# Scheduling of the item-projection trios within the first group: the tensor engine's products and the vector engine's bias adds regrouped by item piece

A Trainium2 kernel in raw Bass, reviewed for correctness before it was run.

## The reference

~~~python
import numpy as np
import jax
import jax.numpy as jnp
def _softmax(x, axis=-1):
    return jax.nn.softmax(x, axis=axis)
def _gelu(x):
    return jax.nn.gelu(x, approximate=True)
def _silu(x):
    return jax.nn.silu(x)
def _sigmoid(x):
    return jax.nn.sigmoid(x)
def _layernorm(x, axis=-1, eps=1e-05):
    m = jnp.mean(x, axis=axis, keepdims=True)
    v = jnp.var(x, axis=axis, keepdims=True)
    return (x - m) / jnp.sqrt(v + eps)
def _scatter_add(tgt, idx, src, axis=0):
    return tgt.at[idx].add(src)
def _segment_sum(src, seg, n):
    return jax.ops.segment_sum(src, seg, n)
kernel_name = 'mk_adj_preln_d1_adj_r2_bb32ed'
def setup_inputs(seed: int=0):
    np.random.seed(seed)
    _w = jnp.asarray
    def _rec_inputs():
        import jax
        import jax.numpy as jnp
        _gk = jax.random.key(seed)
        x = -8.776e-05 + 1 * jax.random.normal(jax.random.fold_in(_gk, 1), (10000, 128), jnp.float32)
        _a = jax.random.bernoulli(jax.random.fold_in(_gk, 2), 0.0016, (10000, 10000))
        _a = jnp.logical_or(_a, jnp.eye(10000, dtype=bool))
        _af = _a.astype(jnp.float32)
        _af = _af * jax.random.uniform(jax.random.fold_in(_gk, 3), (10000, 10000), jnp.float32, 0.05, 1)
        adj = _af
        return (x, adj)
    x, adj = _rec_inputs()
    def _L0_gnn_setup():
        import jax, jax.numpy as jnp
        import numpy as np
        N_USER = 10000
        N_ITEM = 10000
        HID = 128
        key = jax.random.key(seed)
        k1, k2, k3, k4, k5, k6, k7 = jax.random.split(key, 7)
        scale = 1.0 / np.sqrt(HID)
        return {'user_feat': jax.random.normal(k1, (N_USER, HID), dtype=jnp.float32), 'item_feat': jax.random.normal(k2, (N_ITEM, HID), dtype=jnp.float32), 'adj': jax.random.uniform(k3, (N_USER, N_ITEM), dtype=jnp.float32), 'W_item': jax.random.uniform(k4, (HID, HID), dtype=jnp.float32, minval=-scale, maxval=scale), 'b_item': jax.random.uniform(k5, (HID,), dtype=jnp.float32, minval=-scale, maxval=scale), 'W_user': jax.random.uniform(k6, (HID, HID), dtype=jnp.float32, minval=-scale, maxval=scale), 'b_user': jax.random.uniform(k7, (HID,), dtype=jnp.float32, minval=-scale, maxval=scale)}
    _L0_gnn_all = _L0_gnn_setup()
    _L0_gnn_in = {k: v for k, v in _L0_gnn_all.items() if k in ('item_feat', 'W_item', 'b_item', 'W_user', 'b_user')}
    del _L0_gnn_all
    return {'x': x, 'adj': adj, 'L0_gnn_item_feat': _L0_gnn_in['item_feat'], 'L0_gnn_W_item': _L0_gnn_in['W_item'], 'L0_gnn_b_item': _L0_gnn_in['b_item'], 'L0_gnn_W_user': _L0_gnn_in['W_user'], 'L0_gnn_b_user': _L0_gnn_in['b_user']}
def reference(x, adj, L0_gnn_item_feat, L0_gnn_W_item, L0_gnn_b_item, L0_gnn_W_user, L0_gnn_b_user):
    import jax
    import jax.numpy as jnp
    def _L0_gnn_ref(user_feat, item_feat, adj, W_item, b_item, W_user, b_user):
        import jax, jax.numpy as jnp
        import numpy as np
        N_USER = 10000
        N_ITEM = 10000
        HID = 128
        h = item_feat @ W_item.T + b_item
        b = user_feat @ W_user.T + b_user
        return jax.nn.relu(adj @ h + b)
    h = jnp.maximum(_layernorm(x, axis=-1), 0.0)
    x = x + _L0_gnn_ref(h, L0_gnn_item_feat, adj, L0_gnn_W_item, L0_gnn_b_item, L0_gnn_W_user, L0_gnn_b_user)
    return x
_drawn_inputs = setup_inputs
def setup_inputs(seed=0):
    import zlib
    import numpy as np
    out = dict(_drawn_inputs(seed))
    spreads = {}
    factors = {}
    for name, (base, spread) in spreads.items():
        noise = np.random.default_rng([zlib.crc32(name.encode()), seed]).standard_normal(out[name].shape)
        drawn = base * np.exp(spread * noise) if base else spread * noise
        out[name] = jnp.asarray(drawn.astype(out[name].dtype))
    for name, factor in factors.items():
        out[name] = (out[name] * factor).astype(out[name].dtype)
    return out
~~~

## The kernel before

This version passed the check below.

~~~python
from contextlib import ExitStack
import concourse.bass as bass
from concourse import mybir
P = 128
N_USER = 10000
N_ITEM = 10000
HID = 128
EPS = 1e-5
ACC_BANKS = 4
BANK_PITCH = 512
SLOT_W = ACC_BANKS * BANK_PITCH
BANK_W = 512
GROUP_W = ACC_BANKS * BANK_W
GROUPS = -(-N_USER // GROUP_W)
LAST_BANK_W = N_USER - (GROUPS * ACC_BANKS - 1) * BANK_W
BLOCK = 32
SLICES = HID // BLOCK
UNIT_BLOCKS = BANK_W // BLOCK
GROUP_BLOCKS = GROUP_W // BLOCK
WARM_BLOCKS = P // BLOCK
RING_GAP = 96
CHUNKS = N_ITEM // P
REM = N_ITEM - CHUNKS * P
A_SLOTS = 8
S_SLOTS = 4
ROWS_BLOCK = 32
REM_AFTER = 12
TRIO = 3
TRIOS = CHUNKS // TRIO
TRIO_W = TRIO * P
H_BANKS = 2
LEAD = 2
ITEM_SLOTS = 2
PIECE_TRIOS = 2
PIECES = TRIOS // PIECE_TRIOS
PIECE_W = PIECE_TRIOS * TRIO_W
PIECE_TILES = PIECE_TRIOS * TRIO
UNITS = ACC_BANKS
BODY = 12
H_REM_AT = 3 * BODY
REM_AT = H_REM_AT + 4
FREE = 1
SPLIT_TILES = 9
ROWS_AT = 5
PARTS = ACC_BANKS - 1
WARM_FIRST = 5
WARM_THEN = 8
assert 0 < LAST_BANK_W <= BANK_W <= BANK_PITCH and BANK_W % BLOCK == 0 and SLICES * BLOCK == P
assert CHUNKS % TRIO == 0 and PIECES * PIECE_TRIOS == TRIOS
assert REM < ROWS_BLOCK and ACC_BANKS * ROWS_BLOCK <= P
F32 = mybir.dt.float32
F32R = mybir.dt.float32r
ALU = mybir.AluOpType
ACT = mybir.ActivationFunctionType
AX_X = mybir.AxisListType.X
SUM_AT = 14
SUM_EVERY = 2
MEAN_AT = 23
CENTRE_AT = 26
SQUARE_AT = 29
SUM_SQUARES_AT = 30
EVERY = 5
VAR_AT = 48
EPS_AT = 51
SQRT_AT = 54
ROOT_AT = 55
NORM_AT = 57
USER_AT = 59
X_AT = 14
AHEAD = 2
def unit_at(c, at, every):
    k, rest = divmod(c - at, every)
    return k if rest == 0 and 0 <= k < UNITS else None
def bank_w(g, k):
    return LAST_BANK_W if g == GROUPS - 1 and k == ACC_BANKS - 1 else BANK_W
def blocks(g, k):
    return slice(k * UNIT_BLOCKS, k * UNIT_BLOCKS + -(-bank_w(g, k) // BLOCK))
def group_w(g):
    return sum(bank_w(g, k) for k in range(ACC_BANKS))
def graph_layer(nc, adj_tiles, adj_rem, ones_row, item_t, x_slices, x_t, mean_of, w_item_t, b_item_rows, w_user_t, b_user, out_t):
    with ExitStack() as ctx:
        def sb(name, shape, dt=F32):
            return ctx.enter_context(nc.sbuf_tensor(name, shape, dt))
        def sem(name):
            return ctx.enter_context(nc.semaphore(name))
        wi = sb("wi", [P, HID])
        wu = sb("wu", [P, HID])
        bi = sb("bi", [P, HID])
        sb("gap", [P, RING_GAP])
        hi_ring = sb("hi_ring", [P, S_SLOTS, SLOT_W], F32R)
        h_hi = sb("h_hi", [P, CHUNKS, HID], F32R)
        h_lo = sb("h_lo", [P, CHUNKS, HID], F32R)
        ring_at = nc.sbuf_base
        a_ring = sb("a_ring", [P, A_SLOTS, SLOT_W])
        lo_ring = nc.alloc_sbuf_tensor_at("lo_ring", [P, A_SLOTS, SLOT_W], F32R, offset=ring_at)
        a_rem = sb("a_rem", [P, BANK_W])
        h_rem = sb("h_rem", [P, HID])
        items = sb("items", [P, ITEM_SLOTS, PIECE_W])
        items_rem = sb("items_rem", [P, REM])
        h_full = sb("h_full", [P, H_BANKS, TRIO, HID])
        h_full_rem = sb("h_full_rem", [REM, HID])
        spread = sb("spread", [P, P])
        y = sb("y", [P, ACC_BANKS, BANK_W])
        rows = sb("rows", [P, GROUP_BLOCKS, BLOCK])
        normed_t = sb("normed_t", [P, UNIT_BLOCKS, BLOCK])
        squares = normed_t
        stat = sb("stat", [P, 5, GROUP_BLOCKS])
        sums, var, std, inv, root = (stat[:, i, :] for i in range(5))
        banks = [[ctx.enter_context(nc.psum_tensor(f"acc{half}{k}", [P, 512], F32)) for k in range(ACC_BANKS)] for half in range(2)]
        h_banks, h_rem_bank, warm_bank = banks[1][2:4], banks[1][1], banks[1][0]
        def acc_of(g):
            return banks[g % 2]
        def means_of(g):
            return banks[(g + 1) % 2][0][:, 0:GROUP_BLOCKS]
        def variances_of(g):
            return banks[(g + 1) % 2][0][:, GROUP_BLOCKS:2 * GROUP_BLOCKS]
        bias_loaded = sem("bias_loaded")
        w_item_loaded = sem("w_item_loaded")
        user_loaded = sem("user_loaded")
        item_loaded = [sem(f"item_loaded{i}") for i in range(ITEM_SLOTS)]
        item_first_loaded = sem("item_first_loaded")
        item_rem_loaded = sem("item_rem_loaded")
        a_loaded = [sem(f"a_loaded{s}") for s in range(A_SLOTS)]
        part_hi = sem("part_hi")
        part_lo = sem("part_lo")
        rem_loaded = sem("rem_loaded")
        ones_loaded = sem("ones_loaded")
        rows_loaded = [sem(f"rows_loaded{k}") for k in range(UNITS)]
        warm_set = sem("warm_set")
        spread_loaded = sem("spread_loaded")
        h_done = sem("h_done")
        h_summed = sem("h_summed")
        h_hi_set = sem("h_hi_set")
        h_lo_set = sem("h_lo_set")
        h_rem_done = sem("h_rem_done")
        h_rem_summed = sem("h_rem_summed")
        rem_set = sem("rem_set")
        hi_written = sem("hi_written")
        lo_written = sem("lo_written")
        chunk_used = [sem(f"chunk_used{s}") for s in range(S_SLOTS)]
        acc_done = sem("acc_done")
        y_ready = [sem(f"y_ready{k}") for k in range(ACC_BANKS)]
        stored = sem("stored")
        last_stored = sem("last_stored")
        rem_used = sem("rem_used")
        chain = sem("chain")
        summed = sem("summed")
        mean_ready = sem("mean_ready")
        centred_ready = sem("centred_ready")
        squares_ready = sem("squares_ready")
        squares_summed = sem("squares_summed")
        variance_done = sem("variance_done")
        var_ready = sem("var_ready")
        std_ready = sem("std_ready")
        root_ready = sem("root_ready")
        normed_ready = sem("normed_ready")
        normed_t_ready = sem("normed_t_ready")
        user_done = sem("user_done")
        x_loaded = sem("x_loaded")
        block = ctx.enter_context(nc.Block())
        @block.sync
        def _(sp):
            def load_piece(piece):
                slot = piece % ITEM_SLOTS
                if piece >= ITEM_SLOTS:
                    sp.wait_ge(h_done, PIECE_TRIOS * (piece - ITEM_SLOTS + 1))
                sp.dma_start(items[:, slot, :], item_t[:, piece * PIECE_W:(piece + 1) * PIECE_W]).then_inc(item_loaded[slot], 16)
            def load_tile(g, c):
                n = g * CHUNKS + c
                s, old = n % A_SLOTS, n - A_SLOTS
                if old >= 0:
                    sp.wait_ge(chunk_used[old % S_SLOTS], old // S_SLOTS + 1)
                sp.dma_start(a_ring[:, s, 0:group_w(g)], adj_tiles[n, :, 0:group_w(g)]).then_inc(a_loaded[s], 16)
            def load_rem(g):
                if g > 0:
                    sp.wait_ge(rem_used, g)
                for k in range(ACC_BANKS):
                    row = k * ROWS_BLOCK
                    sp.dma_start(a_rem[row:row + REM, 0:bank_w(g, k)], adj_rem[g * ACC_BANKS + k, :, 0:bank_w(g, k)]).then_inc(rem_loaded, 16)
            def store(k):
                sp.wait_ge(y_ready[k], GROUPS)
                sp.dma_start(out_t[GROUPS - 1, :, k, 0:bank_w(GROUPS - 1, k)], y[:, k, 0:bank_w(GROUPS - 1, k)]).then_inc(last_stored, 16)
            sp.dma_start(items[:, 0, 0:TRIO_W], item_t[:, 0:TRIO_W]).then_inc(item_first_loaded, 16)
            load_tile(0, 0)
            sp.dma_start(items[:, 0, TRIO_W:PIECE_W], item_t[:, TRIO_W:PIECE_W]).then_inc(item_loaded[0], 16)
            load_tile(0, 1)
            load_tile(0, 2)
            load_piece(1)
            for c in range(3, A_SLOTS):
                load_tile(0, c)
            sp.dma_start(items_rem[:, :], item_t[:, CHUNKS * P:N_ITEM]).then_inc(item_rem_loaded, 16)
            sp.dma_start(wu[:, :], w_user_t).then_inc(user_loaded, 16)
            sp.dma_start(spread[:, :], mean_of).then_inc(spread_loaded, 16)
            for k in range(ACC_BANKS):
                row = k * ROWS_BLOCK + REM
                sp.dma_start(h_rem[row:row + 1, :], b_user).then_inc(user_loaded, 16)
                sp.dma_start(a_rem[row:row + 1, :], ones_row).then_inc(ones_loaded, 16)
            for g in range(GROUPS):
                for c in range(CHUNKS):
                    if c == REM_AFTER:
                        load_rem(g)
                    if g == 0 and c % PIECE_TILES == 0 and 1 <= c // PIECE_TILES < PIECES - 1:
                        load_piece(c // PIECE_TILES + 1)
                    if g > 0 or c >= A_SLOTS:
                        load_tile(g, c)
            for k in range(ACC_BANKS):
                store(k)
            sp.wait_ge(last_stored, 16 * ACC_BANKS)
        @block.gpsimd
        def _(pool):
            nc.gpsimd.memset(normed_t[:, 0:WARM_BLOCKS, :], 1.0).then_inc(warm_set, 1)
            def load_rows(g, k):
                pool.dma_start(rows[:, blocks(g, k), :], x_slices[g, :, blocks(g, k), :]).then_inc(rows_loaded[k], 16)
            def load_x(g, k):
                pool.dma_start(y[:, k, 0:bank_w(g, k)], x_t[g, :, k, 0:bank_w(g, k)]).then_inc(x_loaded, 16)
            for g in range(GROUPS):
                if g > 0:
                    for k in range(ACC_BANKS):
                        pool.wait_ge(y_ready[k], g)
                        pool.dma_start(out_t[g - 1, :, k, :], y[:, k, :]).then_inc(stored, 16)
                    pool.wait_ge(stored, g * (16 * ACC_BANKS))
                if g == 0:
                    for k in range(UNITS):
                        pool.wait_ge(hi_written, ROWS_AT + EVERY * k)
                        load_rows(0, k)
                for k in range(UNITS):
                    pool.wait_ge(hi_written, g * CHUNKS + X_AT + k * BODY)
                    load_x(g, k)
                if g + 1 < GROUPS:
                    for k in range(UNITS):
                        pool.wait_ge(normed_t_ready, g * UNITS + k + 1)
                        load_rows(g + 1, k)
        @block.scalar
        def _(act):
            act.dma_start(wi[:, :], w_item_t).then_inc(w_item_loaded, 16)
            act.dma_start(bi[:, :], b_item_rows).then_inc(bias_loaded, 16)
            def tile_there(g, c):
                n = g * CHUNKS + c
                act.wait_ge(a_loaded[n % A_SLOTS], (n // A_SLOTS + 1) * 16)
            def slot_free(g, c):
                n = g * CHUNKS + c
                if n >= S_SLOTS:
                    act.wait_ge(chunk_used[n % S_SLOTS], n // S_SLOTS)
            def round_hi(g, c):
                n, cols = g * CHUNKS + c, slice(0, group_w(g))
                tile_there(g, c)
                slot_free(g, c)
                nc.scalar.copy(hi_ring[:, n % S_SLOTS, cols], a_ring[:, n % A_SLOTS, cols]).then_inc(hi_written, 1)
            def round_part(c, k):
                s, r = c % A_SLOTS, c % S_SLOTS
                if k == 0:
                    tile_there(0, c)
                    slot_free(0, c)
                cols = slice(k * BANK_W, (k + 1) * BANK_W)
                nc.scalar.copy(hi_ring[:, r, cols], a_ring[:, s, cols]).then_inc(part_hi if k < PARTS else hi_written, 1)
            def h_round_hi(trio):
                act.wait_ge(h_summed, trio + 1)
                nc.scalar.copy(h_hi[:, trio * TRIO:(trio + 1) * TRIO, :], h_full[:, trio % H_BANKS, :, :]).then_inc(h_hi_set, 1)
            def h_rem_round():
                act.wait_ge(h_rem_summed, 1)
                for k in range(ACC_BANKS):
                    row = k * ROWS_BLOCK
                    nc.scalar.copy(h_rem[row:row + REM, :], h_full_rem[:, :]).then_inc(rem_set, 1)
            def square(g, k):
                u, b = g * UNITS + k, blocks(g, k)
                n = b.stop - b.start
                act.wait_ge(centred_ready, u + 1)
                if k > 0:
                    act.wait_ge(squares_summed, u)
                elif g > 0:
                    act.wait_ge(user_done, u)
                nc.scalar.activation(squares[:, 0:n, :], rows[:, b, :], ACT.Square).then_inc(squares_ready, 1)
            def root_of_var(g):
                act.wait_ge(var_ready, g + 1)
                nc.scalar.activation(std, var, ACT.Sqrt).then_inc(std_ready, 1)
            for g in range(GROUPS):
                for c in range(CHUNKS):
                    if g == 0 and c < SPLIT_TILES:
                        for part in range(ACC_BANKS):
                            if c == 0 and part == 0:
                                h_round_hi(0)
                            round_part(c, part)
                    else:
                        round_hi(g, c)
                    if g == 0 and c in (1, 4):
                        h_round_hi(1 if c == 1 else 2)
                    if g == 0 and c % TRIO == 0 and c >= 2 * TRIO and c // TRIO + 1 < TRIOS:
                        h_round_hi(c // TRIO + 1)
                    if g == 0 and c == REM_AT:
                        h_rem_round()
                    k = unit_at(c, SQUARE_AT, EVERY)
                    if k is not None:
                        square(g, k)
                    if c == SQRT_AT:
                        root_of_var(g)
        @block.vector
        def _(dve):
            def subtract_lo(g, c):
                n, cols = g * CHUNKS + c, slice(0, group_w(g))
                s, r = n % A_SLOTS, n % S_SLOTS
                dve.wait_ge(hi_written, n + 1)
                nc.vector.tensor_tensor(lo_ring[:, s, cols], a_ring[:, s, cols], hi_ring[:, r, cols], ALU.subtract).then_inc(lo_written, 1)
            def subtract_part(c, k):
                s, r = c % A_SLOTS, c % S_SLOTS
                if k < PARTS:
                    dve.wait_ge(part_hi, c * PARTS + k + 1)
                else:
                    dve.wait_ge(hi_written, c + 1)
                cols = slice(k * BANK_W, (k + 1) * BANK_W)
                nc.vector.tensor_tensor(lo_ring[:, s, cols], a_ring[:, s, cols], hi_ring[:, r, cols],
                                        ALU.subtract).then_inc(part_lo if k < PARTS else lo_written, 1)
            def h_add_bias(trio):
                dve.wait_ge(h_done, trio + 1)
                nc.vector.tensor_tensor(h_full[:, trio % H_BANKS, :, :],
                                        h_banks[trio % H_BANKS][:, 0:TRIO_W].rearrange("p (c d) -> p c d", d=HID),
                                        bi[:, :].unsqueeze(1).broadcast_to([P, TRIO, HID]), ALU.add).then_inc(h_summed, 1)
            def h_subtract_lo(trio):
                dve.wait_ge(h_hi_set, trio + 1)
                nc.vector.tensor_tensor(h_lo[:, trio * TRIO:(trio + 1) * TRIO, :], h_full[:, trio % H_BANKS, :, :],
                                        h_hi[:, trio * TRIO:(trio + 1) * TRIO, :], ALU.subtract).then_inc(h_lo_set, 1)
            def h_rem_add_bias():
                dve.wait_ge(h_rem_done, 1)
                nc.vector.tensor_tensor(h_full_rem[:, :], h_rem_bank[0:REM, 0:HID], bi[0:REM, :], ALU.add).then_inc(h_rem_summed, 1)
            def sum_rows(g, k):
                b = blocks(g, k)
                dve.wait_ge(rows_loaded[k], 16 * (g + 1))
                nc.vector.reduce_sum(sums[:, b], rows[:, b, :], AX_X).then_inc(summed, 1)
            def wide(b):
                return [P, b.stop - b.start, BLOCK]
            def centre(g, k):
                b = blocks(g, k)
                dve.wait_ge(mean_ready, g + 1)
                nc.vector.tensor_tensor(rows[:, b, :], rows[:, b, :], means_of(g)[:, b].unsqueeze(2).broadcast_to(wide(b)),
                                        ALU.subtract).then_inc(centred_ready, 1)
            def sum_squares(g, k):
                u, b = g * UNITS + k, blocks(g, k)
                n = b.stop - b.start
                dve.wait_ge(squares_ready, u + 1)
                nc.vector.reduce_sum(sums[:, b], squares[:, 0:n, :], AX_X).then_inc(squares_summed, 1)
            def add_eps(g):
                n = blocks(g, UNITS - 1).stop
                dve.wait_ge(variance_done, g + 1)
                nc.vector.tensor_scalar(var[:, 0:n], variances_of(g)[:, 0:n], EPS, None, ALU.add).then_inc(var_ready, 1)
            steps = 4
            def root_step(g):
                dve.wait_ge(std_ready, g + 1)
                nc.vector.reciprocal(inv, std).then_inc(chain, 1)
                dve.wait_ge(chain, g * steps + 1)
                nc.vector.tensor_tensor(root, inv, var, ALU.mult).then_inc(chain, 1)
                dve.wait_ge(chain, g * steps + 2)
                nc.vector.tensor_tensor(inv, root, std, ALU.add).then_inc(chain, 1)
                dve.wait_ge(chain, g * steps + 3)
                nc.vector.tensor_scalar(root, inv, 0.5, None, ALU.mult).then_inc(chain, 1)
                dve.wait_ge(chain, g * steps + 4)
                nc.vector.reciprocal(inv, root).then_inc(root_ready, 1)
            def norm(g, k):
                u, b = g * UNITS + k, blocks(g, k)
                n = b.stop - b.start
                dve.wait_ge(root_ready, g + 1)
                nc.vector.scalar_tensor_tensor(out=rows[:, b, :], in0=rows[:, b, :], scalar=0.0,
                                               in1=inv[:, b].unsqueeze(2).broadcast_to(wide(b)), op0=ALU.max,
                                               op1=ALU.mult).then_inc(normed_ready, 1)
                dve.wait_ge(normed_ready, u + 1)
                if k > 0:
                    dve.wait_ge(user_done, u)
                nc.vector.transpose(normed_t[:, 0:n, :], rows[:, b, :]).then_inc(normed_t_ready, 1)
            def empty(g, k):
                cols = y[:, k, 0:bank_w(g, k)]
                dve.wait_ge(x_loaded, 16 * ACC_BANKS * (g + 1))
                if k < PARTS:
                    dve.wait_ge(acc_done, g * PARTS + k + 1)
                else:
                    n = (g + 1) * CHUNKS - 1
                    dve.wait_ge(chunk_used[n % S_SLOTS], n // S_SLOTS + 1)
                nc.vector.scalar_tensor_tensor(out=cols, in0=acc_of(g)[k][:, 0:bank_w(g, k)], scalar=0.0, in1=cols,
                                               op0=ALU.max, op1=ALU.add).then_inc(y_ready[k], 1)
            dve.wait_ge(bias_loaded, 16)
            h_add_bias(0)
            for g in range(GROUPS):
                for c in range(CHUNKS):
                    if g == 0 and c < SPLIT_TILES:
                        for part in range(ACC_BANKS):
                            if c == 0 and part == 0:
                                h_subtract_lo(0)
                            subtract_part(c, part)
                            if c == 1 and part == 1:
                                h_add_bias(1)
                    else:
                        subtract_lo(g, c)
                    if g == 0:
                        if c == 2:
                            h_subtract_lo(1)
                        if c == 3:
                            h_add_bias(2)
                        if c == 4:
                            h_subtract_lo(2)
                            h_add_bias(3)
                        if c % TRIO == 0 and c >= 2 * TRIO and c // TRIO + 1 < TRIOS:
                            h_subtract_lo(c // TRIO + 1)
                        if c % TRIO == 1 and c >= 2 * TRIO and c // TRIO + LEAD < TRIOS:
                            h_add_bias(c // TRIO + LEAD)
                        if c == H_REM_AT + 1:
                            h_rem_add_bias()
                    elif c == AHEAD - 1:
                        empty(g - 1, 0)
                        empty(g - 1, 1)
                    elif c == AHEAD:
                        empty(g - 1, 2)
                        empty(g - 1, 3)
                    if c == EPS_AT:
                        add_eps(g)
                    if c == ROOT_AT:
                        root_step(g)
                    for at, every, step in ((SUM_AT, SUM_EVERY, sum_rows), (CENTRE_AT, EVERY, centre),
                                            (SUM_SQUARES_AT, EVERY, sum_squares), (NORM_AT, EVERY, norm)):
                        k = unit_at(c, at, every)
                        if k is not None:
                            step(g, k)
            for k in range(ACC_BANKS):
                empty(GROUPS - 1, k)
        @block.tensor
        def _(pe):
            def warm(times):
                for _ in range(times):
                    warm_in = normed_t[:, 0:WARM_BLOCKS, :].rearrange("p b i -> p (b i)")
                    nc.tensor.matmul(warm_bank[:, 0:P], warm_in, warm_in, start=True, stop=True, skip_group_check=True)
            def h_trio(trio):
                piece, part = divmod(trio, PIECE_TRIOS)
                slot, bank = piece % ITEM_SLOTS, h_banks[trio % H_BANKS]
                if trio == 0:
                    pe.wait_ge(item_first_loaded, 16)
                else:
                    pe.wait_ge(item_loaded[slot], 16 * (piece // ITEM_SLOTS + 1))
                if trio >= H_BANKS:
                    pe.wait_ge(h_summed, trio - H_BANKS + 1)
                for m in range(TRIO):
                    at = part * TRIO_W + m * P
                    last = nc.tensor.matmul(bank[:, m * HID:(m + 1) * HID], items[:, slot, at:at + P], wi[:, :],
                                            start=(m == 0), stop=True, skip_group_check=True)
                last.then_inc(h_done, 1)
            def h_rem_product():
                pe.wait_ge(item_rem_loaded, 16)
                nc.tensor.matmul(h_rem_bank[0:REM, 0:HID], items_rem[:, :], wi[:, :],
                                 start=True, stop=True, skip_group_check=True).then_inc(h_rem_done, 1)
            def mean_product(g):
                n = blocks(g, UNITS - 1).stop
                if g > 0:
                    pe.wait_ge(y_ready[0], g)
                if g == 0:
                    pe.wait_ge(spread_loaded, 16)
                pe.wait_ge(summed, UNITS * (g + 1))
                nc.tensor.matmul(means_of(g)[:, 0:n], spread[:, :], sums[:, 0:n], start=True, stop=True,
                                 skip_group_check=True).then_inc(mean_ready, 1)
            def variance_product(g):
                n = blocks(g, UNITS - 1).stop
                pe.wait_ge(squares_summed, UNITS * (g + 1))
                nc.tensor.matmul(variances_of(g)[:, 0:n], spread[:, :], sums[:, 0:n], start=True, stop=True,
                                 skip_group_check=True).then_inc(variance_done, 1)
            def user_product(g, k):
                if (g, k) == (0, 0):
                    pe.wait_ge(user_loaded, 16 + 16 * ACC_BANKS)
                pe.wait_ge(normed_t_ready, g * UNITS + k + 1)
                columns = normed_t[:, :, :].rearrange("p b i -> p (b i)")[:, 0:bank_w(g, k)]
                nc.tensor.matmul(acc_of(g)[k][:, 0:bank_w(g, k)], wu[:, :], columns, start=False, stop=False,
                                 skip_group_check=True).then_inc(user_done, 1)
            def left_over(g):
                if g == 0:
                    pe.wait_ge(rem_set, ACC_BANKS)
                    pe.wait_ge(ones_loaded, 16 * ACC_BANKS)
                pe.wait_ge(rem_loaded, (g + 1) * (16 * ACC_BANKS))
                for k in range(ACC_BANKS):
                    rows_k = slice(k * ROWS_BLOCK, k * ROWS_BLOCK + REM + 1)
                    last = nc.tensor.matmul(acc_of(g)[k][:, 0:bank_w(g, k)], h_rem[rows_k, :], a_rem[rows_k, 0:bank_w(g, k)],
                                            start=False, stop=False, skip_group_check=True)
                last.then_inc(rem_used, 1)
            def tile(g, c):
                n, acc = g * CHUNKS + c, acc_of(g)
                s, r = n % A_SLOTS, n % S_SLOTS
                split = g == 0 and c < SPLIT_TILES
                for k in range(ACC_BANKS):
                    if split and k < PARTS:
                        pe.wait_ge(part_hi, c * PARTS + k + 1)
                    elif split or k == 0:
                        pe.wait_ge(hi_written, n + 1)
                    if c == 0 and g > 1:
                        pe.wait_ge(y_ready[k], g - 1)
                    cols = slice(k * BANK_W, k * BANK_W + bank_w(g, k))
                    hi, lo = hi_ring[:, r, cols], lo_ring[:, s, cols]
                    nc.tensor.matmul(acc[k][:, 0:bank_w(g, k)], h_lo[:, c, :], hi, start=(c == 0), stop=False, skip_group_check=True)
                    nc.tensor.matmul(acc[k][:, 0:bank_w(g, k)], h_hi[:, c, :], hi, start=False, stop=False, skip_group_check=True)
                    if split and k < PARTS:
                        pe.wait_ge(part_lo, c * PARTS + k + 1)
                    elif split or k == 0:
                        pe.wait_ge(lo_written, n + 1)
                    last = nc.tensor.matmul(acc[k][:, 0:bank_w(g, k)], h_hi[:, c, :], lo, start=False, stop=(c == CHUNKS - 1),
                                            skip_group_check=True)
                    if k == PARTS:
                        last.then_inc(chunk_used[r], 1)
                    elif c == CHUNKS - 1:
                        last.then_inc(acc_done, 1)
            pe.wait_ge(warm_set, 1)
            warm(WARM_FIRST)
            pe.wait_ge(w_item_loaded, 16)
            h_trio(0)
            warm(WARM_THEN)
            for g in range(GROUPS):
                if g > 0:
                    pe.wait_ge(normed_t_ready, g * UNITS)
                if g == 1:
                    pe.wait_ge(h_summed, TRIOS)
                    pe.wait_ge(h_rem_summed, 1)
                for c in range(CHUNKS):
                    if g == 0:
                        if c == 1:
                            h_trio(1)
                        if c in (TRIO, TRIO + 1):
                            h_trio(c - 1)
                        if c % TRIO == 0 and c >= 2 * TRIO and c // TRIO + LEAD < TRIOS:
                            h_trio(c // TRIO + LEAD)
                        if c == H_REM_AT:
                            h_rem_product()
                    if c == MEAN_AT:
                        mean_product(g)
                    if c == VAR_AT:
                        variance_product(g)
                    k = unit_at(c, USER_AT, EVERY)
                    if k is not None:
                        user_product(g, k)
                    if c == REM_AT:
                        left_over(g)
                    if g == 0 and c % TRIO == 0:
                        pe.wait_ge(h_lo_set, c // TRIO + 1)
                    tile(g, c)
def kernel(x, adj, L0_gnn_item_feat, L0_gnn_W_item, L0_gnn_b_item, L0_gnn_W_user, L0_gnn_b_user):
    import numpy as np
    import concourse.bacc as bacc
    from concourse.bass_utils import run_bass_kernel_spmd
    x, adj = np.asarray(x), np.asarray(adj)
    full = CHUNKS * P
    tiles = np.zeros((GROUPS * GROUP_W, CHUNKS, P), np.float32)
    tiles[:N_USER] = adj[:, :full].reshape(N_USER, CHUNKS, P)
    left = np.zeros((GROUPS * GROUP_W, REM), np.float32)
    left[:N_USER] = adj[:, full:]
    x_padded = np.zeros((GROUPS * GROUP_W, HID), np.float32)
    x_padded[:N_USER] = x
    arrays = {
        "adj_tiles": tiles.reshape(GROUPS, GROUP_W, CHUNKS, P).transpose(0, 2, 3, 1).reshape(GROUPS * CHUNKS, P, GROUP_W),
        "adj_rem": left.reshape(GROUPS * ACC_BANKS, BANK_W, REM).transpose(0, 2, 1),
        "ones_row": np.ones((1, BANK_W), np.float32),
        "item_t": np.asarray(L0_gnn_item_feat).T,
        "x_slices": x_padded.reshape(GROUPS, GROUP_BLOCKS, BLOCK, SLICES, BLOCK).transpose(0, 3, 2, 1, 4).reshape(GROUPS, P, GROUP_BLOCKS, BLOCK),
        "x_t": x_padded.reshape(GROUPS, ACC_BANKS, BANK_W, HID).transpose(0, 3, 1, 2),
        "mean_of": np.tile(np.eye(BLOCK, dtype=np.float32) / HID, (SLICES, SLICES)),
        "w_item_t": np.asarray(L0_gnn_W_item).T,
        "b_item_rows": np.tile(np.asarray(L0_gnn_b_item).reshape(1, HID), (P, 1)),
        "w_user_t": np.asarray(L0_gnn_W_user).T,
        "b_user": np.asarray(L0_gnn_b_user).reshape(1, HID),
    }
    nc = bacc.Bacc("TRN2", target_bir_lowering=False, num_devices=1)
    given, args = {}, []
    for name, a in arrays.items():
        a = np.ascontiguousarray(a)
        given[f"in_{name}"] = a
        args.append(nc.dram_tensor(f"in_{name}", a.shape, mybir.dt.from_np(a.dtype), kind="ExternalInput").ap())
    out_t = nc.dram_tensor("out_t", (GROUPS, HID, ACC_BANKS, BANK_W), F32, kind="ExternalOutput").ap()
    graph_layer(nc, *args, out_t)
    r = run_bass_kernel_spmd(nc, [given], core_ids=[0])
    return np.ascontiguousarray(r.results[0]["out_t"].transpose(0, 2, 3, 1).reshape(GROUPS * GROUP_W, HID)[:N_USER])
~~~

## The change

The item projection `h` is computed in trios of three 128-item tiles while the first group's adjacency tiles stream through. The change issues both trios of an item piece back to back on the tensor engine, once every six tiles, so the projection interrupts the accumulation stream half as often and a piece's slot is released sooner. The vector engine's bias adds move to the two tiles that follow each pair. Rounding, the low-part subtraction, loads and the accumulation stay where they were.

~~~diff
--- before.py
+++ after.py
@@ -396,10 +396,11 @@
                             h_subtract_lo(2)
                             h_add_bias(3)
                         if c % TRIO == 0 and c >= 2 * TRIO and c // TRIO + 1 < TRIOS:
                             h_subtract_lo(c // TRIO + 1)
-                        if c % TRIO == 1 and c >= 2 * TRIO and c // TRIO + LEAD < TRIOS:
-                            h_add_bias(c // TRIO + LEAD)
+                        piece_at, part = c // PIECE_TILES * PIECE_TILES, c % PIECE_TILES - 1
+                        if part in range(PIECE_TRIOS) and PIECE_TILES <= c < (PIECES - 1) * PIECE_TILES:
+                            h_add_bias(piece_at // TRIO + LEAD + part)
                         if c == H_REM_AT + 1:
                             h_rem_add_bias()
                     elif c == AHEAD - 1:
                         empty(g - 1, 0)
@@ -514,10 +515,11 @@
                         if c == 1:
                             h_trio(1)
                         if c in (TRIO, TRIO + 1):
                             h_trio(c - 1)
-                        if c % TRIO == 0 and c >= 2 * TRIO and c // TRIO + LEAD < TRIOS:
-                            h_trio(c // TRIO + LEAD)
+                        if c % PIECE_TILES == 0 and PIECE_TILES <= c < (PIECES - 1) * PIECE_TILES:
+                            for part in range(PIECE_TRIOS):
+                                h_trio(c // TRIO + LEAD + part)
                         if c == H_REM_AT:
                             h_rem_product()
                     if c == MEAN_AT:
                         mean_product(g)
~~~

## The check

The check is the build for the chip, then a run in the instruction-level simulator with its race detector on. The run must end, and the outputs must be finite and agree with the reference within bounds. The ways it can end:

A. it passes
B. a data race: two accesses to the same memory (SBUF, PSUM or DRAM) that nothing orders, a PSUM bank conflict among them
C. a semaphore race: a wait that different increments can meet, or an increment or clear that is not ordered with a wait and can change what the wait sees
D. deadlock or hang: instructions wait on each other for ever, whether the build finds the cycle, the simulator stops, or the run times out
E. NaN or inf turns up in an output or on the way
F. wrong values: finite, but they differ from the reference by more than the check allows
G. a read of memory that was never written or still holds another tile's data, or an access out of bounds
H. the build refuses the kernel: no space, an operand or instruction that the hardware rules do not allow, or a check of the builder such as low-precision accumulation
I. the chip stops the program with an error

## The review, before the run

Constants: CHUNKS = 78, TRIOS = 26, PIECE_TILES = 6, PIECES = 13, LEAD = 2, H_BANKS = 2.

**Coverage.** Trios 0 to 3 are still issued by the untouched code.
- On PE, c = 6, 12, …, 66 issues `h_trio(c // TRIO + LEAD + part)`: 4,5 at c=6, 6,7 at c=12, up to 24,25 at c=66. That is 22 trios, 26 in all.
- On DVE, c = 6j+1 and 6j+2 give `piece_at // TRIO + LEAD + part` = 2j+2 and 2j+3, for j = 1 to 11. This is the same set in the same order.
- At c%6 = 0, `part` is −1 and fails the range test. c=1, 2 and c=73, 74 fail the bounds.
- `h_done` and `h_summed` both end at 26, so `pe.wait_ge(h_summed, TRIOS)` is met.

**`h_full`, two slots; the least trusted place.** `h_add_bias(t)` overwrites what trio t−2 left.
- For t=2j+2 at c=6j+1, trio 2j was consumed by `h_subtract_lo` at c=6j−3 (c=4 for j=1).
- For t=2j+3 at c=6j+2, trio 2j+1 was consumed at c=6j, only two tiles earlier but still ahead in DVE's program.
- At the start, `h_subtract_lo(3)` runs at c=6 and `h_add_bias(5)` at c=8.
- ScalarE's read of the old trio is ordered by `dve.wait_ge(h_hi_set, trio + 1)` inside that subtract.
- DVE's own read before its later write relies on in-order execution, as in the passing version. There, `h_add_bias(3)` at c=4 likewise followed `h_subtract_lo(1)` at c=2.
- Trio 2j+3 is next read at c=6j+6 and overwritten at c=6j+8. No live value is lost.

**PSUM `h_banks`.** Adjacent trios use different banks. `pe.wait_ge(h_summed, trio - H_BANKS + 1)` holds each write until the old bank has been read. DVE reads only after `h_done` reaches trio+1. PE may write bank 1 while DVE reads bank 0, which is no collision. `start=(m == 0)` clears only the trio's own bank.

**Deadlock, PE against DVE.** At c=6j, `h_trio(2j+3)` needs `h_summed` ≥ 2j+2, so it needs `h_add_bias(2j+1)`.
- For j ≥ 2, that add is at DVE c=6j−4. For j=1, it is `h_add_bias(3)` at c=4. Both are reachable before PE's tile 6j.
- That add needs `h_done` = 2j+2, issued at PE c=6j−6 (c=4 for j=1).
- DVE at c=6j+1 waits for trios issued before PE's tile 6j. Those need DVE only through c=6j−1, and ACT running up to four tiles ahead.

**Deadlock, ScalarE.** `h_round_hi(2j+2)` at c=6j+3 and `h_round_hi(2j+3)` at c=6j+6 find their sums at c=6j+1 and c=6j+2. The last, trio 25, is rounded at c=72 and summed at c=68. PE's `h_lo_set` waits are unchanged and come after the projections at the same c.

**Items.** Piece j+1 is loaded by SP at c=6j.
- The slot is freed by `h_done` ≥ 2j, which trios 0 to 2j−1 reach before PE c=6j.
- SP has by then waited at most for tile 6j−9. PE therefore never waits on a load that needs PE's own later work.
- Each `item_loaded[slot]` has one load in flight. The next is issued only after both trios of the old piece finish.

**Other work at the same c.**
- c=36: trios 14,15 precede `h_rem_product`; DVE c=37 adds trio 14 and then the remainder.
- c=48: trios 18,19 precede `variance_product`, whose squares are summed by DVE c=45.
- c=26: `h_add_bias(11)` precedes `centre(0, 0)`; it needs PE c=24 and the mean needs PE c=23.
- c=67: `h_add_bias(24)` needs PE c=66; `norm(0, 2)` needs the user product at PE c=64.
- None forms a cycle.

**Names and numerics.** `part` is reused on DVE after its inner loop has ended, and `h_trio` has its own local. Operands, shapes and dtypes are untouched. The accumulation order into the output banks is the same.

Chances: A 94%, B 2%, C 0.5%, D 2%, E 0.3%, F 0.6%, G 0.3%, H 0.2%, I 0.1%.

Forecast: A.

## The result

The version failed with a data race.

~~~text
RaceCondition: Single-core race (core 0)
WRITE(h_full) without proper synchronization with prior op READ(h_full) which is DVE instruction #36, but this WRITE is only synchronized with DVE instructions through #31.
Prior Instruction I-2410 : DVE TensorTensor wait:S[h_hi_set]>=4 out=[dt.float32r@h_lo_set+1152:[[9984, 128], [1, 384]]] in=[dt.float32@h_full_set+384:[[768, 128], [1, 384]], dt.float32r@h_hi_set+1152:[[9984, 128], [1, 384]]] op=AluOpType.subtract  update:S[h_lo_set]++1
Current Instruction I-2430 : DVE TensorTensor wait:S[h_done]>=6 out=[dt.float32@h_full_set+384:[[768, 128], [1, 384]]] in=[dt.float32@acc13_set:[[512, 128], [1, 384]], dt.float32@bi_set:[[128, 128], [0, 3], [1, 128]]] op=AluOpType.add  update:S[h_summed]++1
~~~

## The repair

A later version passed the same check. Against the failing version:

~~~diff
--- before.py
+++ after.py
@@ -311,6 +311,8 @@
                                         ALU.subtract).then_inc(part_lo if k < PARTS else lo_written, 1)
             def h_add_bias(trio):
                 dve.wait_ge(h_done, trio + 1)
+                if trio >= H_BANKS:
+                    dve.wait_ge(h_lo_set, trio - H_BANKS + 1)
                 nc.vector.tensor_tensor(h_full[:, trio % H_BANKS, :, :],
                                         h_banks[trio % H_BANKS][:, 0:TRIO_W].rearrange("p (c d) -> p c d", d=HID),
                                         bi[:, :].unsqueeze(1).broadcast_to([P, TRIO, HID]), ALU.add).then_inc(h_summed, 1)
~~~

## Why

**What conflicts.** The message names two vector-engine instructions on the same half of `h_full`, offset 384, which is slot 1.
- The prior read waits `S[h_hi_set]>=4`, so it is `h_subtract_lo(3)`.
- The current write waits `S[h_done]>=6`, so it is `h_add_bias(5)`. It reuses slot 5 % 2 = 1 and overwrites what trio 3 left there.

**Counting the vector program.** Tiles below `SPLIT_TILES` take four subtractions each.
- `h_add_bias(0)` is #1, `h_subtract_lo(0)` #2 and tile 0's parts #3–6.
- Tile 1 with `h_add_bias(1)` is #7–11. Tile 2's parts are #12–15, then `h_subtract_lo(1)` #16.
- Tile 3's parts are #17–20, then `h_add_bias(2)` #21. Tile 4's parts are #22–25, then `h_subtract_lo(2)` #26 and `h_add_bias(3)` #27.
- Tile 5 is #28–31. Tile 6's parts are #32–35, then `h_subtract_lo(3)` #36.
- Tile 7's parts are #37–40, then `h_add_bias(4)` #41. Tile 8's parts are #42–45, then `h_add_bias(5)` #46.

**Where #31 comes from.** `h_add_bias` waits only on `h_done`, which the tensor engine raises. In the changed code `h_trio(5)` is issued at c=6, before `tile(0, 6)`. The tensor engine has by then waited for `lo_written` ≥ 6 in tile 5, whose sixth increment is #31. The `h_summed` ≥ 4 inside `h_trio(5)` reaches only #27. The path through ScalarE and `hi_written` brings nothing newer. So `h_done` ≥ 6 says nothing about #36.

**Why the earlier version passed.** There `h_trio(5)` was issued at c=9, after tile 8 had waited for `lo_written` ≥ 9, which is #45. The wait on `h_done` therefore carried the completion of #36 by way of the tensor engine. Nothing in `h_add_bias` stated this dependence; the old schedule supplied it.

**Which trios are affected.** For j = 1 to 11, `h_trio(2j+3)` is issued at c=6j, knowing vector work through tile 6j−1. The read by `h_subtract_lo(2j+1)` stands after tile 6j's subtraction. By count the odd trios from 5 to 19 and trio 23 are exposed; before the adds of trios 21 and 25 the vector engine waits on its own `chain` at c=55 and `normed_ready` at c=67, which it raises after those reads. Only trio 5 is reported, the rest are not run. Even trios are covered, since `h_subtract_lo(2j)` runs at c=6j−3, or at c=4 for j=1. The move on the vector side also matters. At the old place, c=10, `hi_written` ≥ 11 would follow ScalarE's wait for `h_summed` ≥ 5, which is #41 (not run).

**The repair.** Both added lines belong to it.
- `dve.wait_ge(h_lo_set, trio - H_BANKS + 1)` asks, for trio 5, for `h_lo_set` ≥ 4. Only `h_subtract_lo` increments that semaphore, once per trio and in order, so its fourth increment is the completion of the reported read.
- `if trio >= H_BANKS:` leaves out the first two trios, which overwrite nothing.

This is a real ordering on the slot's last reader and covers every trio, whatever the tensor engine's schedule. It cannot block for ever: each awaited subtraction stands earlier in the same vector program. The regrouped loops stay as they were, so the regrouping itself passes the check once the slot is guarded.

**Not settled.** No run shows the values this version would have produced, nor whether the regrouping gains time.

## On a chip

Probably only the checker objects: nine vector instructions, #37 to #45, stand between the read and the write, and the Trainium skill's "VectorE: DVE Perf Modes" page says that the next op does not start until the pipe empties unless it is not held. That page also warns that this drain is not a data-visibility fence; its measurements concern a read after a write, where one intervening op was enough, so a write after a read is not settled by anything shown.

## The review in hindsight

The step that went wrong is in the section the review itself called least trusted: "DVE's own read before its later write relies on in-order execution, as in the passing version."

Two things were assumed there. One was that program order on one engine satisfies the race detector. The other was that the passing version relied on it too. The example given, `h_add_bias(3)` after `h_subtract_lo(1)`, does not show that. `h_trio(3)` was issued at c=4, after the tensor engine had waited for `lo_written` ≥ 4, which is #20, and the subtraction was #16. That pair was ordered through `h_done`.

The code shows this elsewhere: `root_step` waits on `chain` between its own vector instructions, and `norm` waits on `normed_ready` before its transpose. Asking which semaphore value proves `h_subtract_lo(3)` complete would have led to `lo_written` ≥ 6 at PE c=6 and a read placed after tile 6's parts.

The review had the needed positions, c=6 for the read and c=8 for the write, but used them only to show that no live value is lost. Its coverage, PSUM, item-slot and deadlock counts do not conflict with the result.

## What to carry to other kernels

When a change issues a producer earlier or groups several together, recheck every buffer whose reuse was guarded only through that producer's semaphore. For each overwrite, name the semaphore value that proves the last read complete, and count what the signalling engine had observed when it raised it. Do this for two instructions on one engine as well, since this race detector did not accept program order there. A direct wait on the last reader's own semaphore survives a move of the producer, as long as that reader is still the last one; an ordering inherited from the schedule may not.
